# A change to a kernel

A Trainium2 kernel in raw Bass. Each change is traced through the code before it is run; then its result is given, and at the end why.

## The inputs

From the reference program:

~~~python
kernel_name = 'mk_dlrm_tower_d1_rec_r8_9b7a50'
~~~

The reference program's inputs, by name, type and shape:

~~~text
r_bottom_mlp_out: float32 [2048, 128]
ids: int32 [2048, 27]
tbl_0: float32 [1250, 128]
tbl_1: float32 [1250, 128]
tbl_2: float32 [125000, 128]
tbl_3: float32 [1250, 128]
tbl_4: float32 [1000, 128]
tbl_5: float32 [1250, 128]
tbl_6: float32 [12500, 128]
tbl_7: float32 [1000, 128]
tbl_8: float32 [1250, 128]
tbl_9: float32 [1000, 128]
tbl_10: float32 [1250, 128]
tbl_11: float32 [1000, 128]
tbl_12: float32 [1000, 128]
tbl_13: float32 [1250, 128]
tbl_14: float32 [1250, 128]
tbl_15: float32 [1000, 128]
tbl_16: float32 [1250, 128]
tbl_17: float32 [12500, 128]
tbl_18: float32 [12500, 128]
tbl_19: float32 [12500, 128]
tbl_20: float32 [1000, 128]
tbl_21: float32 [1250, 128]
tbl_22: float32 [12500, 128]
tbl_23: float32 [1250, 128]
tbl_24: float32 [1000, 128]
tbl_25: float32 [12500, 128]
tbl_26: float32 [12500, 128]
W_top1: float32 [607, 512]
b_top1: float32 [512]
W_top2: float32 [512, 256]
b_top2: float32 [256]
W_top3: float32 [256, 1]
~~~

## The kernel

This version passes the check below. Parts that the changes do not touch are left out, as marked.

~~~python
from contextlib import ExitStack
import concourse.bass as bass
from concourse import mybir
F32 = mybir.dt.float32
F32R = mybir.dt.float32r
I32 = mybir.dt.int32
U32 = mybir.dt.uint32
ALU = mybir.AluOpType
ACT = mybir.ActivationFunctionType
P = 128
QUADS = 4
QS = P // QUADS
HALF = 2 * P
BANK = 512
BANKS = 5
SELECTED = 10
SPAN = 8
RING = 5
TILE_SLOTS = 2
ID_SLOTS = 10
STAGE_OF = [0, 1, 2, 3, 0, 1, 2, 3, 0, 1]
def table_chunks(rows):
    chunks = -(-rows // P)
# ... lines 24 to 26 left out
def dlrm_tower(nc, bottom, ids, sel_ids, gather_tables, select_tables, w_top1, b_top1, w_top2, b_top2, w_top3, out):
    B, D = bottom.shape
    NGA, NSEL = len(gather_tables), len(select_tables)
    NF = NGA + NSEL
    HALVES = B // HALF
    TILES = 2 * HALVES
    PAIRS = NF * (NF - 1) // 2
    H1, H2 = w_top1.shape[1], w_top2.shape[1]
    M1, M2 = H1 // P, H2 // P
    QN = HALF // QUADS
    assert D == P and w_top1.shape[0] == D + PAIRS + D and NF < QS and M1 == 4 and M2 == 2
    NG = NF - 1
    PAIR_ROWS = [min(P, PAIRS - a) for a in range(0, PAIRS, P)]
    CH = len(PAIR_ROWS)
    X_ORDER = [CH] + list(reversed(range(CH)))
    ONES = PAIR_ROWS[-1]
    X_ROWS = PAIR_ROWS[:-1] + [ONES + 1, D]
    PACKS = []
    for f in range(1, NF):
        k, g = f * (f - 1) // 2, 0
        while g < f:
            n = min(f - g, P - k % P)
            PACKS.append((f, g, n, k // P, k % P))
# ... lines 50 to 59 stand in the diff
    shapes = sorted({t.shape[0] for t in select_tables})
    FOURS = []
    for rows in shapes:
        of_shape = [i for i in range(NSEL) if select_tables[i].shape[0] == rows]
# ... lines 64 to 66 left out
    CHUNKS = [table_chunks(t.shape[0])[1] for t in select_tables]
    CHUNK_AT = [sum(CHUNKS[:i]) for i in range(NSEL)]
    TWOS = [(four[a:a + 2], k, chunks) for four, k, chunks in FOURS for a in range(0, len(four), 2)]
    TWOS = TWOS[:1] + TWOS[-1:] + TWOS[1:-2] + [([i], k, chunks) for four, k, chunks in TWOS[-2:-1] for i in four]
# ... lines 71 to 76 left out
    SETS = [TWOS] + [FOURS] * (HALVES - 1)
    ONEHOTS = [[(j, c) for j, (_, _, chunks) in enumerate(sets) for c in range(chunks)] for sets in SETS]
    OH_AT = [sum(len(one) for one in ONEHOTS[:h]) for h in range(HALVES + 1)]
    ROW_IDS = sorted({c for _, _, c in FOURS})
    ROW_AT = {c: sum(x for x in ROW_IDS if x < c) for c in ROW_IDS}
    GRAMS = P // QUADS // SPAN
    TWO = QUADS // 2
    SIDE = P // 2
    ROWS = SIDE + TWO * NF
    COLS = TWO * NG
    def rows_behind(h, j):
        if h:
            return {len(FOURS) - 2: range(NGR - 1), len(FOURS) - 1: range(NGR - 1, NGR)}.get(j, range(0))
# ... lines 90 to 101 stand in the diff
        claim(*key)
        signal(*key)
    def take_select(h, j):
        for b in range(-(-len(SETS[h][j][0]) // 2)):
            claim("select", h, j, b)
    def take_rows(t, groups=range(NGR)):
# ... lines 108 to 124 stand in the diff
            take_rows(t, [g])
    take_gram(0)
    take_gram(1)
    take_select(1, 0)
    take_rows(2)
    take_select(1, 1)
    take_select(1, 2)
# ... lines 132 to 154 stand in the diff
    out_v = out.rearrange("(m s t b) one -> t m s (b one)", s=QUADS, t=2, b=QS)
    grams = nc.dram_tensor("grams", [TILES, QUADS, NF, NG, QS], F32, kind="Internal").ap()
    with ExitStack() as ctx:
        def sb(name, shape, dt=F32):
            return ctx.enter_context(nc.sbuf_tensor(name, shape, dt))
        def sem(name):
            return ctx.enter_context(nc.semaphore(name))
        ident = sb("ident", [P, P])
# ... lines 163 to 165 left out
        onehot = sb("onehot", [P, RING, 4 * HALF], F32R)
        tab_hi = sb("tab_hi", [P, sum(CHUNKS), D], F32R)
        tab_lo = sb("tab_lo", [P, sum(CHUNKS), D], F32R)
        emb = sb("emb", [P, TILE_SLOTS, NGA, D])
        embT = sb("embT", [P, 2, P, NF])
        inter = sb("inter", [P, COLS, QS])
        misc = sb("misc", [P, (CH + 1) * HALF])
        with nc.sbuf_tensor("raw_hi", [P, M1 + 2, HALF], F32) as raw_hi, nc.sbuf_tensor("raw_lo", [P, M1 + 2, HALF], F32) as raw_lo:
# ... lines 174 to 200 stand in the diff
        row_idf = ctx.enter_context(nc.psum_tensor("row_idf", [P, sum(ROW_IDS)], F32))
        gram = ctx.enter_context(nc.psum_tensor("gram", [P, 2, SPAN, SIDE], F32))
        hi_banks = gram[:, :, :, :].rearrange("p n q c -> p n (q c)")
        ids_loaded = [sem("ids_loaded_first"), sem("ids_loaded_second"), sem("ids_loaded_rest")]
        ids_bc_first = [sem(f"ids_bc_first_{j}") for j in range(len(TWOS))]
        ids_bc_loaded = [sem(f"ids_bc_loaded_{j}") for j in range(len(FOURS))]
        row_id_ready = sem("row_id_ready")
# ... lines 208 to 213 left out
        piece_hi = sem("piece_hi")
        w1_loaded = [sem(f"w1_loaded_{c}") for c in range(CH + 1)]
        w2_loaded = sem("w2_loaded")
        w1_bot_summed = sem("w1_bot_summed")
        w1_hi_ready = sem("w1_hi_ready")
        w1_split = sem("w1_split")
        ones_ready = sem("ones_ready")
# ... lines 221 to 226 stand in the diff
        onehot_used = sem("onehot_used")
        filled = sem("filled")
        freed = [sem(f"freed_{b}") for b in range(BANKS)]
        grammed = sem("grammed")
# ... lines 231 to 236 stand in the diff
        bot_loaded = sem("bot_loaded")
        bottom_hi_ready = sem("bottom_hi_ready")
        y_stored = sem("y_stored")
        block = ctx.enter_context(nc.Block())
        def bank(*key):
            return work[:, use[key][0], :]
        def is_filled(eng, *key):
            eng.wait_ge(filled, fill[key])
        def is_freed(eng, *key):
            eng.wait_ge(freed[use[key][0]], use[key][1] + 1)
        def freeing(*key):
            return freed[use[key][0]]
        def by_tile(*key):
            return bank(*key)[:, 0:HALF].rearrange("d (s t b) -> d t s b", s=QUADS, t=2)
        def load_packs_of_tile(eng, t, packs, loaded):
            at = t % 2 * QUADS
            for f, g, n, c, k in packs:
                eng.dma_start(packed[k:k + n, c, at * QS:(at + QUADS) * QS].rearrange("k (s n) -> k s n", s=QUADS),
                              grams[t, :, f, g:g + n, :].rearrange("s k n -> k s n")).then_inc(loaded[c], 16)
        def store_quads(eng, t, quads):
            for q in quads:
                row, col = q // TWO * SIDE + q % TWO * NF, q % TWO * NG
# ... lines 259 to 265 left out
        def _(sp):
# ... lines 267 to 275 left out
            for n, i in enumerate(TABLE_ORDER):
# ... lines 277 to 284 left out
                k, chunks = table_chunks(select_tables[i].shape[0])
# ... lines 286 to 300 left out
            for j, (four, _, _) in enumerate(FOURS):
                sp.wait_ge(onehot_ready, max(n for n, (two, _) in enumerate(ONEHOTS[0]) if SETS[0][two][0][0] in four) + 1)
                load_ids(1, j)
                if j == 0:
                    load_w1(X_ORDER[CH])
                    sp.dma_start(raw_w2[:, 1, :, :], w_top2.rearrange("(c p) n -> p c n", p=P)).then_inc(w2_loaded, 16)
            sp.wait_ge(table_hi, NSEL)
            sp.wait_ge(table_lo, len(PIECES))
            sp.dma_start(bot[:, :, :], bottom_v[0]).then_inc(bot_loaded, 16)
            for h in range(HALVES):
                if 0 < h < HALVES - 1:
# ... lines 312 to 332 stand in the diff
                    sp.wait_ge(ones_ready, 1)
                if h + 1 < HALVES:
                    load_packs(sp, h, PACKS, packs_loaded)
                else:
                    load_packs_of_tile(sp, 2 * h + 1, SP_PACKS, packs_loaded)
            is_freed(sp, "y", 0)
            sp.dma_start(out_v[0], y_rows[0:HALVES, :].rearrange("m (s b) -> m s b", s=QUADS)).then_inc(y_stored, 16)
            sp.wait_ge(y_stored, 32)
        @block.gpsimd
        def _(pool):
# ... lines 343 to 348 left out
            for t in range(TILES):
# ... lines 350 to 353 left out
                for g, features in enumerate(GROUPS):
                    if t >= TILE_SLOTS:
                        is_filled(pool, "rows", t - TILE_SLOTS, g)
                    for f in features:
                        pool.indirect_dma_start(
                            out=emb[:, t % TILE_SLOTS, f, :], out_offset=None, in_=gather_tables[f],
                            in_offset=bass.IndirectOffsetOnAxis(ap=ids_all[:, t % ID_SLOTS, f:f + 1].bitcast(U32), axis=0),
# ... lines 361 to 367 stand in the diff
        def _(pe):
            def take_bank(*key):
                b, n = use[key]
                if n:
                    pe.wait_ge(freed[b], n)
                return work[:, b, :]
            def select(h, j):
                four, k, chunks = SETS[h][j]
                banks = [take_bank("select", h, j, b) for b in range(-(-len(four) // 2))]
                for c in range(chunks):
                    at = OH_AT[h] + ONEHOTS[h].index((j, c))
                    pe.wait_ge(onehot_ready, at + 1)
                    for i, f in enumerate(four):
                        if h == 0 and c == 0:
                            pe.wait_ge(table_hi, TABLE_ORDER.index(f) + 1)
                        if h == 0 and c % PIECE == 0:
                            pe.wait_ge(table_lo, PIECE_AT[TABLE_ORDER.index(f), c] + 1)
                        out = banks[i // 2][:, i % 2 * HALF:(i % 2 + 1) * HALF]
                        for part in (tab_hi, tab_lo):
                            mm = nc.tensor.matmul(out, part[0:k, CHUNK_AT[f] + c, :], onehot[0:k, at % RING, i * HALF:(i + 1) * HALF],
                                                  start=(c == 0 and i % 2 == 0 and part is tab_hi),
                                                  stop=(c == chunks - 1 and part is tab_lo), skip_group_check=True)
                    mm.then_inc(onehot_used, 1)
            def rows(t, groups):
                for g in groups:
                    features = GROUPS[g]
                    pe.wait_ge(gathered[t % TILE_SLOTS][g], (t // TILE_SLOTS + 1) * 16 * len(features))
                    out = take_bank("rows", t, g)
                    for j, f in enumerate(features):
                        last = nc.tensor.transpose(out[:, j * P:(j + 1) * P], emb[:, t % TILE_SLOTS, f, :], ident[:, :])
                    last.then_inc(filled, 1)
            def products(t, us):
                for b, n in enumerate(upto["gram", t]):
                    pe.wait_ge(freed[b], n)
                for u in us:
                    n = t * GRAMS + u
                    if n >= 2:
                        pe.wait_ge(extracted, n - 1)
                    for q in range(SPAN):
                        a = (u * SPAN + q) * QUADS
                        for side in range(2):
                            two = tile_embT(t)[:, a + side * TWO:a + (side + 1) * TWO, :]
                            last = nc.tensor.matmul(gram[side * SIDE:side * SIDE + TWO * NF, n % 2, q, 0:COLS], two.rearrange("d s f -> d (s f)"),
                                                    two[:, :, 0:NG], start=True, stop=True)
                    last.then_inc(grammed, 1)
            def bottom_rows(h):
                pe.wait_ge(bot_loaded, (h + 1) * 16)
                out = take_bank("bottom", h)
# ... lines 416 to 460 stand in the diff
                select(0, j)
                for t, g in FIRST_ROWS[j]:
                    rows(t, [g])
            products(0, range(GRAMS))
            select(1, 0)
            products(1, range(GRAMS))
            rows(2, range(NGR))
            select(1, 1)
            select(1, 2)
            products(2, range(GRAMS))
# ... lines 471 to 497 stand in the diff
            is_filled(eng, "rows", t, g)
            copy(tile_embT(t)[:, :, f:f + k],
                 bank("rows", t, g)[:, 0:k * P].rearrange("d (f n) -> d n f", n=P)).then_inc(freeing("rows", t, g), 1)
        @block.vector
        def _(dve):
            dve.memset(ident[:, :], 0.0).then_inc(ident_zeroed, 1)
# ... lines 504 to 506 left out
            def split_piece(p):
                n, a, count = PIECES[p]
                i = TABLE_ORDER[n]
                rows = slice(CHUNK_AT[i] + a, CHUNK_AT[i] + a + count)
# ... lines 511 to 513 left out
            def one_hot(h, n):
                j, c = ONEHOTS[h][n]
                four, k, chunks = SETS[h][j]
                at = OH_AT[h] + n
# ... lines 518 to 527 left out
            def sum_w1_bottom():
                dve.wait_ge(w1_loaded[CH], 32)
                nc.vector.tensor_tensor(raw_w1[:, 1, CH, :], raw_w1[:, 1, CH, :], raw_w1[:, 0, CH, :], ALU.add).then_inc(w1_bot_summed, 1)
            def split_w1(c):
                k = X_ROWS[c]
                dve.wait_ge(w1_hi_ready, X_ORDER.index(c) + 1)
                nc.vector.tensor_tensor(w1_lo[0:k, c, :], raw_w1[0:k, 1, c, :], w1_hi[0:k, c, :].bitcast(F32), ALU.subtract).then_inc(w1_split, 1)
            def split_w2():
# ... lines 536 to 571 stand in the diff
                    for i in SETS[0][j][0]:
                        split_piece(PIECE_AT[TABLE_ORDER.index(i), c // PIECE * PIECE])
            for n in range(len(ONEHOTS[1])):
                if n == RING:
                    sum_w1_bottom()
                if n == 8 + RING:
# ... lines 578 to 580 left out
                    dve.wait_ge(table_hi, NSEL)
                    dve.memset(packed[ONES // QS * QS:ONES + 1, CH - 1, :], 1.0).then_inc(ones_ready, 1)
                one_hot(1, n)
            split_bottom(0)
# ... lines 585 to 605 stand in the diff
                n, a, count = PIECES[p]
                act.wait_ge(table_staged[STAGE_OF[n]], 32 * STAGE_OF[:n + 1].count(STAGE_OF[n]))
                if p >= 2:
                    act.wait_ge(table_lo, p - 1)
                nc.scalar.copy(hi_banks[0:K, p % 2, 0:count * D].bitcast(F32R), stage[STAGE_OF[n]][0:K, a * D:(a + count) * D]).then_inc(piece_hi, 1)
            def round_table(n):
                i = TABLE_ORDER[n]
                rows = slice(CHUNK_AT[i], CHUNK_AT[i] + CHUNKS[i])
                nc.scalar.copy(tab_hi[0:K, rows, :].rearrange("p c d -> p (c d)"), stage[STAGE_OF[n]][0:K, 0:CHUNKS[i] * D]).then_inc(table_hi, 1)
            def round_first(j):
                for p in PIECES_OF[j][:2]:
                    round_piece(p)
                round_table(PIECES[PIECES_OF[j][0]][0])
            def round_others(j):
                if len(TWOS[j][0]) > 1:
# ... lines 621 to 630 stand in the diff
                    act.wait_ge(w1_bot_summed, 1)
                else:
                    act.wait_ge(w1_loaded[c], 32 if c == CH - 1 else 16)
                nc.scalar.copy(w1_hi[0:k, c, :], raw_w1[0:k, 1, c, :]).then_inc(w1_hi_ready, 1)
            def round_w2():
                act.wait_ge(w2_loaded, 16)
                nc.scalar.copy(w2_hi[:, :, :].rearrange("p c n -> p (c n)"), raw_w2[:, 1, :, :].rearrange("p c n -> p (c n)")).then_inc(w2_hi_ready, 1)
            def select_out(h, j):
                four, k, chunks = SETS[h][j]
                act.wait_ge(onehot_used, OH_AT[h] + max(x for x, one in enumerate(ONEHOTS[h]) if one[0] == j) + 1)
                for b in range(-(-len(four) // 2)):
                    two = four[2 * b:2 * b + 2]
                    f, n = NGA + two[0], len(two)
                    chosen = bank("select", h, j, b)[:, 0:n * HALF].rearrange("d (f i p) -> d i p f", f=n, p=P)
                    if h == 1:
                        nc.scalar.copy(tile_embT(2)[:, :, f:f + n], chosen[:, 0, :, :])
                        nc.scalar.copy(tile_embT(3)[:, :, f:f + n], chosen[:, 1, :, :]).then_inc(freeing("select", h, j, b), 1)
                    else:
                        nc.scalar.copy(embT[:, :, :, f:f + n], chosen).then_inc(freeing("select", h, j, b), 1)
            def extract(t, u):
                n = t * GRAMS + u
                act.wait_ge(grammed, n + 1)
                if t:
                    act.wait_ge(stored, 16 * QUADS * t)
                nc.scalar.copy(inter[0:ROWS, :, u * SPAN:(u + 1) * SPAN],
# ... lines 656 to 662 stand in the diff
                    k = X_ROWS[c]
                    act.wait_ge(packs_loaded[c], 16 * PACKS_OF[c] * (h + 1))
# ... lines 665 to 687 stand in the diff
            def rows_all(t):
                for g in range(NGR):
                    rows_out(act, nc.scalar.copy, t, g)
            def extract_all(t):
                for u in range(GRAMS):
                    extract(t, u)
            round_first(0)
            round_others(0)
            round_first(1)
            for j in range(len(TWOS)):
                if j + 1 < len(TWOS):
                    round_others(j + 1)
# ... lines 700 to 707 stand in the diff
            for c in X_ORDER:
                round_w1(c)
            round_w2()
# ... lines 711 to 714 left out
            select_out(1, 2)
            extract_all(2)
            round_bottom(0)
# ... lines 718 to 751 stand in the diff
            act.dma_start(out_v[1], y_rows[HALVES:, :].rearrange("m (s b) -> m s b", s=QUADS)).then_inc(y_stored, 16)
NF = 27
D = 128
def kernel(**inputs):
# ... lines 756 to 761 left out
    def take(name, a):
        a = _np.ascontiguousarray(a)
        arrays[f"in_{name}"] = a
        return nc.dram_tensor(f"in_{name}", a.shape, _mybir.dt.from_np(a.dtype), kind="ExternalInput").ap()
# ... lines 766 to 771 left out
    at = [D + a * (a - 1) // 2 + b for a, b in pairs]
# ... lines 773 to 785 left out
~~~

## The check

Each version is built for the chip and then run in the instruction-level simulator with its race detector on. The run must end, and the outputs must be finite and agree with the reference within bounds. A version can fail by a data race, a semaphore race, a deadlock, NaN or inf, wrong values, a read of memory that it has not written, or a refusal by the build. The simulator fills memory that was never written with NaN and refuses most reads of bytes that still belong to an earlier tile.

## Change 1, to the kernel above

~~~diff
--- before.py
+++ after.py
@@ -50,10 +50,11 @@
             k, g = k + n, g + n
     PACKS.sort(key=lambda pack: -pack[3])
     PACKS_OF = [len([pack for pack in PACKS if pack[3] == c]) for c in range(CH)]
-    POOL_PACKS = PACKS[5::6]
+    POOL_PACKS = PACKS[2::5]
     SP_PACKS, ACT_PACKS = [[pack for pack in PACKS if pack not in POOL_PACKS][n::2] for n in range(2)]
-    EARLY_PACKS = [PACKS[n::2] for n in range(2)]
-    POOL_PACKS_OF, EARLY_POOL_OF = [[len([pack for pack in packs if pack[3] == c]) for c in range(CH)] for packs in (POOL_PACKS, EARLY_PACKS[1])]
+    EARLY_POOL, EARLY_ACT = PACKS[1::4], PACKS[3::8]
+    EARLY_SP = [pack for pack in PACKS if pack not in EARLY_POOL + EARLY_ACT]
+    POOL_PACKS_OF, EARLY_POOL_OF = [[len([pack for pack in packs if pack[3] == c]) for c in range(CH)] for packs in (POOL_PACKS, EARLY_POOL)]
     assert CH == 3
     NGR = -(-NGA // 4)
     GROUPS = [list(range(g * NGA // NGR, (g + 1) * NGA // NGR)) for g in range(NGR)]
@@ -90,12 +91,16 @@
         return range(0)
     FIRST_ROWS = [[], [(0, 0)], [(0, 1), (0, 2)], [(0, 3), (0, 4)], [(1, 0), (1, 1)], [(1, 2), (1, 3), (1, 4)]]
     assert len(TWOS) == len(FIRST_ROWS) and NGR == 5 and len(FOURS) == 3 and HALVES > 3
+    TAIL = TILES - 3
+    LAST_ROWS = [range(0, 2), range(2, NGR - 1), range(NGR - 1, NGR)]
     SET_START = [four[0] for four, _, _ in TWOS]
-    use, fill, used, upto = {}, {}, [0] * BANKS, {}
+    use, fill, used, upto, embedded = {}, {}, [0] * BANKS, {}, [0] * BANKS
     def claim(*key):
         n = use["next"] = use.get("next", -1) + 1
         use[key] = (n % BANKS, used[n % BANKS])
         used[n % BANKS] += 1
+        if key[0] in ("select", "rows"):
+            embedded[n % BANKS] = used[n % BANKS]
     def signal(*key):
         fill[key] = len(fill) + 1
     def take(*key):
@@ -108,17 +113,7 @@
         for g in groups:
             take("rows", t, g)
     def take_gram(t):
-        upto["gram", t] = list(used)
-    def take_mlp(h, *layers):
-        for layer in layers:
-            for m in range({"mlp1": 2, "mlp2": M2, "mlp3": 1}[layer]):
-                take(layer, h, m)
-    def claim_mlp1(h):
-        for m in range(2):
-            claim("mlp1", h, m)
-    def signal_mlp1(h):
-        for m in range(2):
-            signal("mlp1", h, m)
+        upto["gram", t] = list(embedded)
     for j in range(len(TWOS)):
         take_select(0, j)
         for t, g in FIRST_ROWS[j]:
@@ -132,23 +127,48 @@
     take_gram(2)
     take("bottom", 0)
     take_rows(3)
+    take("mlp1", 0)
+    take("mlp1", 1)
+    take("turn", 0)
     take_gram(3)
-    take_mlp(0, "mlp1")
-    take("bottom", 1)
+    take("mlp2", 0)
     for h in range(2, HALVES):
-        for j in range(len(SETS[h])):
-            take_select(h, j)
-            take_rows(2 * h, rows_behind(h, j))
-        take("bottom", h)
+        b, a, last = 2 * h - 3, 2 * h - 2, h + 1 == HALVES
+        take_select(h, 0)
+        take_select(h, 1)
+        take_rows(2 * h, rows_behind(h, 1))
+        take("turn", b)
+        take_select(h, 2)
+        take_rows(2 * h, rows_behind(h, 2))
+        take("mlp2", b)
+        take("bottom", h - 1)
         take_gram(2 * h)
-        take_mlp(h - 2, "mlp2", "mlp3")
-        take_rows(2 * h + 1)
-        take_gram(2 * h + 1)
-        take_mlp(h - 1, "mlp1")
-    claim_mlp1(HALVES - 1)
-    take_mlp(HALVES - 2, "mlp2", "mlp3")
-    signal_mlp1(HALVES - 1)
-    take_mlp(HALVES - 1, "mlp2", "mlp3")
+        if last:
+            take("mlp1", a)
+            take("bottom", h)
+            take_rows(2 * h + 1, LAST_ROWS[0])
+            take("turn", a)
+            take_rows(2 * h + 1, LAST_ROWS[1])
+            take("mlp2", a)
+            take_rows(2 * h + 1, LAST_ROWS[2])
+            take_gram(2 * h + 1)
+        else:
+            take_rows(2 * h + 1)
+            take("mlp1", a)
+            take("mlp1", a + 1)
+            take("turn", a)
+            take_gram(2 * h + 1)
+            take("mlp2", a)
+    take("mlp1", TILES - 3)
+    take("turn", TILES - 3)
+    take("mlp1", TILES - 2)
+    take("mlp2", TILES - 3)
+    claim("mlp1", TILES - 1)
+    take("turn", TILES - 2)
+    take("mlp2", TILES - 2)
+    signal("mlp1", TILES - 1)
+    take("turn", TILES - 1)
+    take("mlp2", TILES - 1)
     take("y", 0)
     ids_v = ids.rearrange("(n p) f -> p n f", p=P)
     bottom_v = bottom.rearrange("(m b p) d -> m p b d", b=HALF // P, p=P)
@@ -174,27 +194,38 @@
             pass
         with nc.sbuf_tensor("embT_third", [P, P, NF], F32) as embT_third:
             pass
-        with (nc.sbuf_tensor("raw_x", [P, 2, M1 + 2, HALF], F32), nc.sbuf_tensor("raw_h2", [P, M2, HALF], F32), nc.sbuf_tensor("raw_w1", [P, 2, CH + 1, H1], F32) as raw_w1,
+        with (nc.sbuf_tensor("raw_x", [P, 2, M1 + 2, HALF], F32), nc.sbuf_tensor("raw_bc", [P, 2, H2], F32), nc.sbuf_tensor("raw_w1", [P, 2, CH + 1, H1], F32) as raw_w1,
               nc.sbuf_tensor("raw_w2", [P, 2, M1, H2], F32) as raw_w2):
             pass
         x_hi = sb("x_hi", [P, M1 + 2, HALF], F32R)
         x_lo = sb("x_lo", [P, M1 + 2, HALF], F32R)
-        h2 = sb("h2", [P, M2, HALF])
+        b2_bc = sb("b2_bc", [P, H2])
+        w3_bc = sb("w3_bc", [P, H2])
         w1_hi = sb("w1_hi", [P, CH + 1, H1], F32R)
         w1_lo = sb("w1_lo", [P, CH + 1, H1], F32R)
         w2_hi = sb("w2_hi", [P, M1, H2], F32R)
         w2_lo = sb("w2_lo", [P, M1, H2], F32R)
-        small = sb("small", [P, 2 * M2])
-        w3, b2 = small[:, 0:M2], small[:, M2:2 * M2]
-        assert P * NF <= 2 * (M1 + 2) * HALF + M2 * HALF
+        assert P * NF <= 2 * (M1 + 2) * HALF + 2 * H2
         y = row_id[:, 0:TILES].bitcast(F32)
         y_rows = misc[0:TILES, CH * HALF:CH * HALF + P]
         packed = misc[:, 0:CH * HALF].rearrange("p (c n) -> p c n", c=CH)
         bot = misc[:, CH * HALF:(CH + 1) * HALF].rearrange("p (b d) -> p b d", d=D)
-        PAIRS_AT, ODD_AT, H1_AT = 2, M1 + 1, [3, 4, 1, 2]
+        BOTTOM_AT, PAIRS_AT, H1_AT = 0, 1, M1
         stage = [misc, inter[:, :, :].rearrange("p c n -> p (c n)")] + [raw[:, 1:, :].rearrange("p c n -> p (c n)") for raw in (raw_hi, raw_lo)]
         assert max(CHUNKS) * D <= min(COLS * QS, (M1 + 1) * HALF) and D * (HALF // P) == HALF and CH == 3 and len(TABLE_ORDER) == len(STAGE_OF)
         assert all(CHUNKS[i] * D <= (CH + 1) * HALF for n, i in enumerate(TABLE_ORDER) if STAGE_OF[n] == 0)
+        def h1_raw(t):
+            return emb[:, 0, (t - TAIL) * M1:(t - TAIL + 1) * M1, :].rearrange("p c d -> p (c d)") if t >= TAIL else raw_hi[:, H1_AT:, :].rearrange("p c n -> p (c n)")
+        def h1_hi(t):
+            return onehot[:, t - TAIL, 0:H1] if t >= TAIL else x_hi[:, H1_AT:, :].rearrange("p c n -> p (c n)")
+        def h1_lo(t):
+            return onehot[:, t - TAIL, H1:2 * H1] if t >= TAIL else x_lo[:, H1_AT:, :].rearrange("p c n -> p (c n)")
+        def scaled(t):
+            return emb[:, 0, 3 * M1 + (t - TAIL - 1) * M2:3 * M1 + (t - TAIL) * M2, :].rearrange("p c d -> p (c d)") if t > TAIL else raw_lo[:, H1_AT, :]
+        def bottom_hi(h):
+            return onehot[:, RING - 1, 0:HALF] if h + 1 == HALVES else x_hi[:, BOTTOM_AT, :]
+        def bottom_lo(h):
+            return onehot[:, RING - 1, HALF:2 * HALF] if h + 1 == HALVES else x_lo[:, BOTTOM_AT, :]
         def tile_embT(t):
             return embT_third if t == 2 else embT[:, 0 if t == 3 else t % 2, :, :]
         work = ctx.enter_context(nc.psum_tensor("work", [P, BANKS, BANK], F32))
@@ -221,6 +252,7 @@
         w2_hi_ready = sem("w2_hi_ready")
         w2_split = sem("w2_split")
         h1_hi_ready = sem("h1_hi_ready")
+        y_ready = sem("y_ready")
         weights_loaded = sem("weights_loaded")
         gathered = [[sem(f"gathered_{t}_{g}") for g in range(NGR)] for t in range(TILE_SLOTS)]
         onehot_ready = sem("onehot_ready")
@@ -231,6 +263,7 @@
         extracted = sem("extracted")
         stored = sem("stored")
         packs_loaded = [sem(f"packs_loaded_{c}") for c in range(CH)]
+        packs_early = [sem(f"packs_early_{c}") for c in range(CH)]
         packs_pool = [sem(f"packs_pool_{c}") for c in range(CH)]
         packed_hi_ready = sem("packed_hi_ready")
         packed_split = sem("packed_split")
@@ -312,21 +345,20 @@
                     sp.wait_ge(onehot_ready, OH_AT[h + 1])
                     for j in range(len(FOURS)):
                         load_ids(h + 1, j)
+                if h:
+                    is_filled(sp, "bottom", h - 1)
+                    sp.dma_start(bot[:, :, :], bottom_v[h]).then_inc(bot_loaded, 16)
                 store(2 * h)
                 if 2 * h + 2 == TILES - ID_SLOTS:
                     is_filled(sp, "rows", 2 * h + 1, NGR - 1)
                     sp.dma_start(ids_all[:, 0:2 * h + 2, :], ids_v[:, ID_SLOTS:, :]).then_inc(ids_loaded[2], 16)
-                if 0 < h < HALVES - 1:
-                    n = h if h > 1 else 0
-                    is_filled(sp, "bottom", n)
-                    sp.dma_start(bot[:, :, :], bottom_v[n + 1]).then_inc(bot_loaded, 16)
+                if h == 1:
+                    for row, wide in ((b_top2, b2_bc), (w_top3.rearrange("n one -> (n one)"), w3_bc)):
+                        sp.dma_start(wide[:, :], row.rearrange("(o n) -> o n", o=1).to_broadcast([P, H2])).then_inc(weights_loaded, 16)
                 if h + 1 == HALVES:
                     sp.wait_ge(packed_split, CH * h)
-                    load_packs_of_tile(sp, 2 * h, EARLY_PACKS[0], packs_loaded)
+                    load_packs_of_tile(sp, 2 * h, EARLY_SP, packs_early)
                 store(2 * h + 1)
-                if h == 1:
-                    is_filled(sp, "bottom", 1)
-                    sp.dma_start(bot[:, :, :], bottom_v[2]).then_inc(bot_loaded, 16)
                 if 0 < h < HALVES - 1:
                     sp.wait_ge(packed_split, CH * h)
                 elif h == 0:
@@ -361,7 +393,7 @@
                         ).then_inc(gathered[t % TILE_SLOTS][g], 16)
             pool.wait_ge(packed_split, CH * (HALVES - 1))
             pool.wait_ge(stored, 16 * QUADS * (TILES - 1))
-            load_packs_of_tile(pool, TILES - 2, EARLY_PACKS[1], packs_pool)
+            load_packs_of_tile(pool, TILES - 2, EARLY_POOL, packs_pool)
             pool.wait_ge(stored, 16 * QUADS * TILES)
             load_packs_of_tile(pool, TILES - 1, POOL_PACKS, packs_pool)
         @block.tensor
@@ -416,45 +448,40 @@
                 for b in range(HALF // P):
                     last = nc.tensor.transpose(out[:, b * P:(b + 1) * P], bot[:, b, :], ident[:, :])
                 last.then_inc(filled, 1)
-            def mlp1(h, chunks=X_ORDER):
-                if h == 0:
+            def mlp1(t, chunks=X_ORDER):
+                h, side = t // 2, slice(t % 2 * P, (t % 2 + 1) * P)
+                if t == 0:
                     pe.wait_ge(w1_split, CH + 1)
-                blocks = [(take_bank if X_ORDER[0] in chunks else bank)("mlp1", h, m // 2)[:, m % 2 * HALF:(m % 2 + 1) * HALF] for m in range(M1)]
+                out = (take_bank if X_ORDER[0] in chunks else bank)("mlp1", t)
                 for c in chunks:
-                    n = X_ORDER.index(c)
-                    k, at = X_ROWS[c], h % 2 * ODD_AT if c == CH else PAIRS_AT + c
+                    n, k = X_ORDER.index(c), X_ROWS[c]
                     if c == CH:
                         is_freed(pe, "bottom", h)
+                        hi, lo = bottom_hi(h)[:, side], bottom_lo(h)[:, side]
                     else:
-                        pe.wait_ge(packed_split, h * CH + n)
-                    for m, out in enumerate(blocks):
-                        cols = slice(m * P, (m + 1) * P)
-                        nc.tensor.matmul(out, w1_hi[0:k, c, cols], x_hi[0:k, at, :], start=(n == 0 and m % 2 == 0), stop=False, skip_group_check=True)
-                        nc.tensor.matmul(out, w1_hi[0:k, c, cols], x_lo[0:k, at, :], start=False, stop=False, skip_group_check=True)
-                        last = nc.tensor.matmul(out, w1_lo[0:k, c, cols], x_hi[0:k, at, :], start=False, stop=(n == CH), skip_group_check=True)
-                        if n == CH and m % 2:
-                            last.then_inc(filled, 1)
-            def mlp2(h):
-                if h == 0:
-                    pe.wait_ge(weights_loaded, 16 * 2)
+                        pe.wait_ge(packed_split, h * CH + n if h + 1 < HALVES else (h + t % 2) * CH + n)
+                        hi, lo = x_hi[0:k, PAIRS_AT + c, side], x_lo[0:k, PAIRS_AT + c, side]
+                    nc.tensor.matmul(out, hi, w1_hi[0:k, c, :], start=(n == 0), stop=False, skip_group_check=True)
+                    nc.tensor.matmul(out, hi, w1_lo[0:k, c, :], start=False, stop=False, skip_group_check=True)
+                    last = nc.tensor.matmul(out, lo, w1_hi[0:k, c, :], start=False, stop=(n == CH), skip_group_check=True)
+                if X_ORDER[-1] in chunks:
+                    last.then_inc(filled, 1)
+            def turn(t):
+                is_freed(pe, "mlp1", t)
+                out = take_bank("turn", t)
+                for c in range(M1):
+                    last = nc.tensor.transpose(out[:, c * P:(c + 1) * P], h1_raw(t)[:, c * P:(c + 1) * P], ident[:, :])
+                last.then_inc(filled, 1)
+            def mlp2(t):
+                if t == 0:
                     pe.wait_ge(w2_split, 1)
-                for m in range(M2):
-                    out = take_bank("mlp2", h, m)[:, 0:HALF]
-                    for c in range(M1):
-                        if m == 0:
-                            is_freed(pe, "mlp1", h, c // 2)
-                        cols, at = slice(m * P, (m + 1) * P), H1_AT[c]
-                        nc.tensor.matmul(out, w2_hi[:, c, cols], x_hi[:, at, :], start=(c == 0), stop=False)
-                        nc.tensor.matmul(out, w2_hi[:, c, cols], x_lo[:, at, :], start=False, stop=False)
-                        last = nc.tensor.matmul(out, w2_lo[:, c, cols], x_hi[:, at, :], start=False, stop=(c == M1 - 1))
-                    last.then_inc(filled, 1)
-            def mlp3(h):
-                out = take_bank("mlp3", h, 0)
-                for c in range(M2):
-                    is_freed(pe, "mlp2", h, c)
-                    for t in range(HALF // P):
-                        last = nc.tensor.matmul(out[:, t:t + 1], h2[:, c, t * P:(t + 1) * P], w3[:, c:c + 1],
-                                                start=(c == 0 and t == 0), stop=(c == M2 - 1), skip_group_check=True)
+                out = take_bank("mlp2", t)[:, 0:H2]
+                is_freed(pe, "turn", t)
+                for c in range(M1):
+                    hi, lo = h1_hi(t)[:, c * P:(c + 1) * P], h1_lo(t)[:, c * P:(c + 1) * P]
+                    nc.tensor.matmul(out, hi, w2_hi[:, c, :], start=(c == 0), stop=False)
+                    nc.tensor.matmul(out, hi, w2_lo[:, c, :], start=False, stop=False)
+                    last = nc.tensor.matmul(out, lo, w2_hi[:, c, :], start=False, stop=(c == M1 - 1))
                 last.then_inc(filled, 1)
             pe.wait_ge(ident_ready, 1)
             for j in range(len(TWOS)):
@@ -471,27 +498,49 @@
             bottom_rows(0)
             rows(3, range(NGR))
             mlp1(0)
+            mlp1(1)
+            turn(0)
             products(3, range(GRAMS))
-            bottom_rows(1)
+            mlp2(0)
             for h in range(2, HALVES):
-                for j in range(len(FOURS)):
-                    select(h, j)
-                    rows(2 * h, rows_behind(h, j))
-                bottom_rows(h)
-                mlp2(h - 2)
+                b, a = 2 * h - 3, 2 * h - 2
+                select(h, 0)
+                select(h, 1)
+                rows(2 * h, rows_behind(h, 1))
+                turn(b)
+                select(h, 2)
+                rows(2 * h, rows_behind(h, 2))
+                mlp2(b)
+                bottom_rows(h - 1)
                 products(2 * h, range(GRAMS))
-                mlp3(h - 2)
-                rows(2 * h + 1, range(NGR))
-                mlp1(h - 1)
-                products(2 * h + 1, range(GRAMS))
-            mlp1(HALVES - 1, X_ORDER[:1])
-            mlp2(HALVES - 2)
-            mlp3(HALVES - 2)
-            mlp1(HALVES - 1, X_ORDER[1:])
-            mlp2(HALVES - 1)
-            mlp3(HALVES - 1)
+                if h + 1 < HALVES:
+                    rows(2 * h + 1, range(NGR))
+                    mlp1(a)
+                    mlp1(a + 1)
+                    turn(a)
+                    products(2 * h + 1, range(GRAMS))
+                    mlp2(a)
+            mlp1(TILES - 4)
+            bottom_rows(HALVES - 1)
+            rows(TILES - 1, LAST_ROWS[0])
+            turn(TILES - 4)
+            rows(TILES - 1, LAST_ROWS[1])
+            mlp2(TILES - 4)
+            rows(TILES - 1, LAST_ROWS[2])
+            products(TILES - 1, range(GRAMS))
+            mlp1(TILES - 3)
+            mlp1(TILES - 1, X_ORDER[:1])
+            turn(TILES - 3)
+            mlp1(TILES - 2)
+            mlp2(TILES - 3)
+            turn(TILES - 2)
+            mlp1(TILES - 1, X_ORDER[1:2])
+            mlp2(TILES - 2)
+            mlp1(TILES - 1, X_ORDER[2:])
+            turn(TILES - 1)
+            mlp2(TILES - 1)
             out = take_bank("y", 0)
-            is_freed(pe, "mlp3", HALVES - 1, 0)
+            pe.wait_ge(y_ready, TILES)
             nc.tensor.transpose(out[0:TILES, 0:P], y, ident[:, :]).then_inc(filled, 1)
         def rows_out(eng, copy, t, g):
             f, k = GROUPS[g][0], len(GROUPS[g])
@@ -536,36 +585,55 @@
                 dve.wait_ge(w2_hi_ready, 1)
                 nc.vector.tensor_tensor(w2_lo[:, :, :].rearrange("p c n -> p (c n)"), raw_w2[:, 1, :, :].rearrange("p c n -> p (c n)"),
                                         w2_hi[:, :, :].bitcast(F32).rearrange("p c n -> p (c n)"), ALU.subtract).then_inc(w2_split, 1)
-            def split_h1(h):
-                for b in range(M1 // 2):
-                    at = H1_AT[2 * b]
-                    dve.wait_ge(h1_hi_ready, h * (M1 // 2) + b + 1)
-                    nc.vector.scalar_tensor_tensor(out=x_lo[:, at:at + 2, :].rearrange("p m n -> p (m n)"), in0=bank("mlp1", h, b), scalar=0.0,
-                                                   in1=x_hi[:, at:at + 2, :].bitcast(F32).rearrange("p m n -> p (m n)"),
-                                                   op0=ALU.max, op1=ALU.subtract).then_inc(freeing("mlp1", h, b), 1)
-            def relu2_last():
-                h = HALVES - 2
-                for m in range(M2):
-                    is_filled(dve, "mlp2", h, m)
-                    nc.vector.tensor_scalar(h2[:, m, :], bank("mlp2", h, m)[:, 0:HALF], b2[:, m:m + 1], 0.0, ALU.add, ALU.max).then_inc(freeing("mlp2", h, m), 1)
-            def round_last(c):
-                h, k = HALVES - 1, X_ROWS[c]
-                is_filled(dve, "mlp2", h - 1, M2 - 1)
-                dve.wait_ge(packs_loaded[c], 16 * (PACKS_OF[c] * (h + 2) - POOL_PACKS_OF[c] - EARLY_POOL_OF[c]))
-                dve.wait_ge(packs_pool[c], 16 * (POOL_PACKS_OF[c] + EARLY_POOL_OF[c]))
-                nc.vector.tensor_copy(x_hi[0:k, PAIRS_AT + c, :], packed[0:k, c, :]).then_inc(packed_hi_ready, 1)
+            def split_h1(t):
+                dve.wait_ge(h1_hi_ready, t + 1)
+                if 0 < t < TAIL:
+                    dve.wait_ge(y_ready, t)
+                nc.vector.tensor_tensor(h1_lo(t), bank("turn", t), h1_hi(t).bitcast(F32), ALU.subtract).then_inc(freeing("turn", t), 1)
+            def add_b2(t):
+                if t == 0:
+                    dve.wait_ge(weights_loaded, 16 * 2)
+                if t:
+                    dve.wait_ge(y_ready, t)
+                is_filled(dve, "mlp2", t)
+                nc.vector.tensor_tensor(scaled(t), bank("mlp2", t)[:, 0:H2], b2_bc[:, :], ALU.add).then_inc(freeing("mlp2", t), 1)
+            def result(t):
+                at = t % 2 * HALVES + t // 2
+                is_freed(dve, "mlp2", t)
+                nc.vector.scalar_tensor_tensor(out=scaled(t), in0=scaled(t), scalar=0.0, in1=w3_bc[:, :], op0=ALU.max, op1=ALU.mult,
+                                               accum_out=y[:, at:at + 1]).then_inc(y_ready, 1)
+            def round_last(t, c):
+                side, k = slice(t % 2 * P, (t % 2 + 1) * P), X_ROWS[c]
+                is_filled(dve, "mlp1", t - 2)
+                if t + 1 < TILES:
+                    dve.wait_ge(packs_early[c], 16 * (PACKS_OF[c] - EARLY_POOL_OF[c]))
+                    dve.wait_ge(packs_pool[c], 16 * EARLY_POOL_OF[c])
+                else:
+                    dve.wait_ge(packs_loaded[c], 16 * (PACKS_OF[c] * HALVES - POOL_PACKS_OF[c]))
+                    dve.wait_ge(packs_pool[c], 16 * (EARLY_POOL_OF[c] + POOL_PACKS_OF[c]))
+                nc.vector.tensor_copy(x_hi[0:k, PAIRS_AT + c, side], packed[0:k, c, side]).then_inc(packed_hi_ready, 1)
+            def relu_last(t):
+                is_filled(dve, "mlp1", t)
+                nc.vector.tensor_scalar(h1_raw(t), bank("mlp1", t), 0.0, None, ALU.max).then_inc(freeing("mlp1", t), 1)
+            def round_h1_last(t):
+                is_filled(dve, "turn", t)
+                nc.vector.tensor_copy(h1_hi(t), bank("turn", t)).then_inc(h1_hi_ready, 1)
+            def split_packed_last(t, chunks):
+                side = slice(t % 2 * P, (t % 2 + 1) * P)
+                for c in chunks:
+                    n, k = X_ORDER[1:].index(c), X_ROWS[c]
+                    round_last(t, c)
+                    dve.wait_ge(packed_hi_ready, (HALVES - 1 + t % 2) * CH + n + 1)
+                    nc.vector.tensor_tensor(x_lo[0:k, PAIRS_AT + c, side], packed[0:k, c, side], x_hi[0:k, PAIRS_AT + c, side].bitcast(F32), ALU.subtract).then_inc(packed_split, 1)
             def split_packed(h):
                 for n, c in enumerate(X_ORDER[1:]):
-                    if h + 1 == HALVES:
-                        round_last(c)
                     k = X_ROWS[c]
                     dve.wait_ge(packed_hi_ready, h * CH + n + 1)
                     nc.vector.tensor_tensor(x_lo[0:k, PAIRS_AT + c, :], packed[0:k, c, :], x_hi[0:k, PAIRS_AT + c, :].bitcast(F32), ALU.subtract).then_inc(packed_split, 1)
             def split_bottom(h):
-                at = h % 2 * ODD_AT
                 dve.wait_ge(bottom_hi_ready, h + 1)
-                nc.vector.tensor_tensor(x_lo[:, at, :].rearrange("d (t s b) -> d t s b", t=2, s=QUADS), by_tile("bottom", h),
-                                        x_hi[:, at, :].bitcast(F32).rearrange("d (t s b) -> d t s b", t=2, s=QUADS), ALU.subtract).then_inc(freeing("bottom", h), 1)
+                nc.vector.tensor_tensor(bottom_lo(h).rearrange("d (t s b) -> d t s b", t=2, s=QUADS), by_tile("bottom", h),
+                                        bottom_hi(h).bitcast(F32).rearrange("d (t s b) -> d t s b", t=2, s=QUADS), ALU.subtract).then_inc(freeing("bottom", h), 1)
             for n, (j, c) in enumerate(ONEHOTS[0]):
                 one_hot(0, n)
                 if c % PIECE == PIECE - 1 or c == SETS[0][j][2] - 1:
@@ -585,21 +653,44 @@
             split_packed(0)
             for g in range(1, NGR, 2):
                 rows_out(dve, nc.vector.tensor_copy, 3, g)
+            split_h1(0)
             for h in range(2, HALVES):
+                b, a = 2 * h - 3, 2 * h - 2
                 for n in range(len(ONEHOTS[h])):
                     if n == RING:
-                        if h == 2:
-                            split_bottom(1)
-                        split_h1(h - 2)
+                        add_b2(b - 1)
                     one_hot(h, n)
-                split_bottom(h)
+                result(b - 1)
+                split_h1(b)
+                split_bottom(h - 1)
                 split_packed(h - 1)
-                for g in range(1, NGR, 2):
-                    rows_out(dve, nc.vector.tensor_copy, 2 * h + 1, g)
-            split_h1(HALVES - 2)
-            relu2_last()
-            split_packed(HALVES - 1)
-            split_h1(HALVES - 1)
+                add_b2(b)
+                result(b)
+                if h + 1 < HALVES:
+                    for g in range(1, NGR, 2):
+                        rows_out(dve, nc.vector.tensor_copy, 2 * h + 1, g)
+                    split_h1(a)
+            split_bottom(HALVES - 1)
+            rows_out(dve, nc.vector.tensor_copy, TILES - 1, 1)
+            split_h1(TILES - 4)
+            rows_out(dve, nc.vector.tensor_copy, TILES - 1, 3)
+            add_b2(TILES - 4)
+            result(TILES - 4)
+            split_packed_last(TILES - 2, X_ORDER[1:])
+            relu_last(TILES - 3)
+            round_h1_last(TILES - 3)
+            split_h1(TILES - 3)
+            relu_last(TILES - 2)
+            add_b2(TILES - 3)
+            result(TILES - 3)
+            split_packed_last(TILES - 1, X_ORDER[1:2])
+            split_h1(TILES - 2)
+            split_packed_last(TILES - 1, X_ORDER[2:])
+            add_b2(TILES - 2)
+            result(TILES - 2)
+            split_h1(TILES - 1)
+            add_b2(TILES - 1)
+            result(TILES - 1)
         @block.scalar
         def _(act):
             def round_piece(p):
@@ -621,10 +712,6 @@
                     round_table(PIECES[PIECES_OF[j][-1]][0])
                 for p in PIECES_OF[j][2:]:
                     round_piece(p)
-            def load_small():
-                with nc.allow_non_contiguous_dma(reason="a few hundred elements"):
-                    act.dma_start(w3[:, :], w_top3.rearrange("(c p) one -> p (c one)", p=P)).then_inc(weights_loaded, 16)
-                    act.dma_start(b2[:, :], b_top2.rearrange("(c p) -> p c", p=P)).then_inc(weights_loaded, 16)
             def round_w1(c):
                 k = X_ROWS[c]
                 if c == CH:
@@ -656,7 +743,7 @@
                                gram[0:ROWS, n % 2, :, 0:COLS].rearrange("f q g -> f g q")).then_inc(extracted, 1)
             def round_packed(h):
                 if h:
-                    is_filled(act, "mlp2", h - 1, M2 - 1)
+                    is_filled(act, "mlp1", 2 * h - 1)
                 else:
                     act.wait_ge(ones_ready, 1)
                 for c in X_ORDER[1:]:
@@ -665,23 +752,17 @@
                     nc.scalar.copy(x_hi[0:k, PAIRS_AT + c, :], packed[0:k, c, :]).then_inc(packed_hi_ready, 1)
             def round_bottom(h):
                 is_filled(act, "bottom", h)
-                if h > 1:
-                    is_filled(act, "mlp1", h - 2, 1)
-                nc.scalar.copy(x_hi[:, h % 2 * ODD_AT, :].rearrange("d (t s b) -> d t s b", t=2, s=QUADS), by_tile("bottom", h)).then_inc(bottom_hi_ready, 1)
-            def relu1(h):
-                for b in range(M1 // 2):
-                    at = H1_AT[2 * b]
-                    is_filled(act, "mlp1", h, b)
-                    nc.scalar.activation(x_hi[:, at:at + 2, :].rearrange("p m n -> p (m n)"), bank("mlp1", h, b), ACT.Relu).then_inc(h1_hi_ready, 1)
-            def relu2(h, ms=range(M2)):
-                if h == 0:
-                    act.wait_ge(weights_loaded, 16 * 2)
-                for m in ms:
-                    is_filled(act, "mlp2", h, m)
-                    nc.scalar.activation(h2[:, m, :], bank("mlp2", h, m)[:, 0:HALF], ACT.Relu, bias=b2[:, m:m + 1]).then_inc(freeing("mlp2", h, m), 1)
-            def result(h):
-                is_filled(act, "mlp3", h, 0)
-                nc.scalar.copy(y.rearrange("p (t m) -> p t m", t=2)[:, :, h], bank("mlp3", h, 0)[:, 0:HALF // P]).then_inc(freeing("mlp3", h, 0), 1)
+                if 0 < h < HALVES - 1:
+                    is_filled(act, "mlp1", 2 * h - 1)
+                nc.scalar.copy(bottom_hi(h).rearrange("d (t s b) -> d t s b", t=2, s=QUADS), by_tile("bottom", h)).then_inc(bottom_hi_ready, 1)
+            def relu1(t):
+                if 0 < t < TAIL:
+                    is_filled(act, "mlp2", t - 1)
+                is_filled(act, "mlp1", t)
+                nc.scalar.activation(h1_raw(t), bank("mlp1", t), ACT.Relu).then_inc(freeing("mlp1", t), 1)
+            def round_h1(t):
+                is_filled(act, "turn", t)
+                nc.scalar.copy(h1_hi(t), bank("turn", t)).then_inc(h1_hi_ready, 1)
             def rows_even(t):
                 for g in range(0, NGR, 2):
                     rows_out(act, nc.scalar.copy, t, g)
@@ -700,8 +781,6 @@
                 select_out(0, j)
                 if j + 2 < len(TWOS):
                     round_first(j + 2)
-                elif j + 2 == len(TWOS):
-                    load_small()
                 for t, g in FIRST_ROWS[j]:
                     rows_out(act, nc.scalar.copy, t, g)
             extract_all(0)
@@ -718,34 +797,46 @@
             round_packed(0)
             rows_even(3)
             relu1(0)
+            round_h1(0)
             extract_all(3)
-            round_bottom(1)
             for h in range(2, HALVES):
+                b, a = 2 * h - 3, 2 * h - 2
                 act.wait_ge(grammed, 2 * h * GRAMS)
-                for j in range(len(FOURS)):
-                    select_out(h, j)
-                    for g in rows_behind(h, j):
-                        rows_out(act, nc.scalar.copy, 2 * h, g)
-                round_bottom(h)
+                relu1(b)
+                select_out(h, 0)
+                select_out(h, 1)
+                for g in rows_behind(h, 1):
+                    rows_out(act, nc.scalar.copy, 2 * h, g)
+                round_h1(b)
+                select_out(h, 2)
+                for g in rows_behind(h, 2):
+                    rows_out(act, nc.scalar.copy, 2 * h, g)
+                round_bottom(h - 1)
                 round_packed(h - 1)
-                for u in range(GRAMS):
-                    extract(2 * h, u)
-                    if u < M2:
-                        relu2(h - 2, [u])
-                result(h - 2)
-                rows_even(2 * h + 1)
-                relu1(h - 1)
-                extract_all(2 * h + 1)
+                extract_all(2 * h)
+                if h + 1 < HALVES:
+                    rows_even(2 * h + 1)
+                    relu1(a)
+                    round_h1(a)
+                    extract_all(2 * h + 1)
             last = HALVES - 1
+            relu1(TILES - 4)
+            round_bottom(last)
+            rows_out(act, nc.scalar.copy, TILES - 1, 0)
+            round_h1(TILES - 4)
+            rows_out(act, nc.scalar.copy, TILES - 1, 2)
+            rows_out(act, nc.scalar.copy, TILES - 1, 4)
+            act.wait_ge(packed_split, CH * last)
+            act.wait_ge(stored, 16 * QUADS * (TILES - 1))
+            load_packs_of_tile(act, TILES - 2, EARLY_ACT, packs_early)
+            extract_all(TILES - 1)
             act.wait_ge(extracted, TILES * GRAMS)
             store_quads(act, TILES - 1, range(TWO, QUADS))
-            act.wait_ge(packed_split, CH * last)
             act.wait_ge(stored, 16 * QUADS * TILES)
             load_packs_of_tile(act, TILES - 1, ACT_PACKS, packs_loaded)
-            result(last - 1)
-            relu1(last)
-            relu2(last)
-            result(last)
+            round_h1(TILES - 2)
+            relu1(TILES - 1)
+            round_h1(TILES - 1)
             is_filled(act, "y", 0)
             nc.scalar.copy(y_rows, bank("y", 0)[0:TILES, 0:P]).then_inc(freeing("y", 0), 1)
             is_freed(act, "y", 0)
~~~

### Trace

1. The hunks in order:
   - Pack lists: `POOL_PACKS` becomes `PACKS[2::5]`, and the early tile is split into `EARLY_POOL`, `EARLY_ACT` and `EARLY_SP`.
   - Bank plan: `embedded` replaces `used` in `take_gram`, and claims are now per tile for `mlp1`, `turn`, `mlp2`.
   - SBUF: `h2` and `small` go, `b2_bc` and `w3_bc` come. `h1_raw`, `h1_hi`, `h1_lo`, `scaled`, `bottom_hi/lo` alias x, raw, emb and onehot.
   - Semaphores: `y_ready` and `packs_early` are new; `packs_pool` stays.
   - SP: bottom loads move, broadcast loads are added, early packs go to `packs_early`.
   - Pool: early list on `packs_pool`, then the last list on `packs_pool`.
   - PE: `mlp1(t)`, `turn(t)`, `mlp2(t)`, new order.
   - DVE and ACT: matching evacuations, with a new tail.

2. Pack lists. `PACKS[1::4]` takes indices 1, 5, 9, 13, 17, 21, 25 and `PACKS[3::8]` takes 3, 11, 19, 27. They are disjoint, and `EARLY_SP` is the remainder, so each pack is loaded once. The `packs_early[c]` total is `16 * (PACKS_OF[c] - EARLY_POOL_OF[c])`, which is the DVE wait. `packs_loaded[c]` gets HALVES-1 full sets plus the last set without the pool's share: `PACKS_OF[c] * HALVES - POOL_PACKS_OF[c]`, also the wait. The totals agree.

3. Does `embedded` let a gram start too early? `products` must see every evacuation into embT. Each bank's uses are freed in sequence because `take_bank` waits for `freed[b], n`. Waiting for the count at the last select or rows claim covers every earlier one. Closed.

4. Bank order in the tail. The claims run mlp1 T-3, turn T-3, mlp1 T-2, mlp2 T-3, mlp1 T-1 (T = TILES): five consecutive, hence five different banks. PE opens mlp1 T-1 early, directly after mlp1 T-3. The previous user of that bank is the claim five back, rows(T-1, group 4), freed by ACT before `extract_all(TILES-1)`. Its `signal` comes after mlp2 T-2, and PE finishes `mlp1(TILES-1, X_ORDER[2:])` after `mlp2(TILES-2)`. The `filled` numbers match.

5. Aliases. `raw_hi` and `raw_lo` are allocated and released before `x_hi` and `x_lo`, so `h1_raw(t)` and `h1_hi(t)` share x_hi blocks 4 and 5 for t < T-3. `round_h1` waits for turn(t) to be filled, so the raw bytes have been read. `relu1(t)` waits for mlp2(t-1), the last reader of h1_hi. `split_h1(t)` waits for `y_ready` t before it overwrites `scaled(t-1)` in x_lo. These close.

6. embT_third needs 128*27 = 3456 elements; x_hi, x_lo and the two broadcast rows give 3072 + 512 = 3584. It therefore overlaps b2_bc and w3_bc. SP loads them at h == 1 after `store(2)`, which follows extraction of tile 2, unless the left-out body of `store` differs. A value before the load is not read, since `add_b2(0)` waits for `weights_loaded` 32.

7. Tail aliases. `h1_raw(T-3..T-1)` uses emb slot 0, features 0 to 11, and `scaled(T-2)`, `scaled(T-1)` use 12 to 15, while NGA is 27 - 10 = 17. Tile T-2's rows were transposed before mlp1(T-3) on PE, and the write waits for that fill. Onehot slots 0 to 2 and 4 are written after all selects. 2*H1 = 1024 = 4*HALF, so the width fits.

8. Same-engine DVE dependences. `result` waits `is_freed(dve, "mlp2", t)`, the increment of `add_b2`. `split_h1(T-3)` waits `h1_hi_ready` T-2, which includes the DVE's own rounding. The Trainium skill's VectorE page says DRAIN alone does not make such a read safe; here each has a semaphore. Does `h1_hi_ready` with two incrementing engines race? ACT's `round_h1(TILES-2)` needs turn(T-2), which needs `relu_last(TILES-2)`, issued after the DVE's wait. Ordered.

9. Early tile data. `round_last(T-2, c)` overwrites side 0 after mlp1(T-4), the last reader of side 0; T-1 waits for mlp1(T-3). `packed_hi_ready` reaches CH*(HALVES-1) from ACT and then comes from DVE only. PE waits `(h + t % 2) * CH + n`, equal to the split counts.

10. Deadlock in the middle trip, h = 3: b = 3, a = 4. PE turn(3) needs relu1(3), which needs mlp2(2), issued in the prior trip. mlp2(3) needs split_h1(3), which needs result(2), and that needs add_b2(2) on the filled mlp2(2). SP loads bottom 3 after bottom 2 fills. No cycle. In the tail, the early packs need stored 16*QUADS*(T-1), extracted in the loop; `products(T-1)` needs DVE groups 1 and 3, evacuated before the DVE blocks on packs. No cycle.

11. `packs_pool`. Pool issues `load_packs_of_tile(pool, TILES - 2, EARLY_POOL, packs_pool)`, waits `stored, 16 * QUADS * TILES`, then issues `load_packs_of_tile(pool, TILES - 1, POOL_PACKS, packs_pool)`. Formerly the printed DVE wait was for the sum of both lists. Now DVE first executes `dve.wait_ge(packs_pool[c], 16 * EARLY_POOL_OF[c])` for tile T-2, a partial count. Can the later list's increments meet it?

12. What orders the second list behind the early one? Only `stored`. It counts grams stores, and needs extract(T-1), products(T-1), and the DVE evacuations of rows groups 1 and 3. All of these precede `split_packed_last(TILES - 2, ...)` in DVE order. ACT waits for `stored` and issues its own early loads, but waits on no completion in `packs_pool`. PE reaches products(T-1) before mlp1(T-3). So nothing in the chain requires that the early pool loads have landed or that DVE has passed its wait.

13. Does queue order close it? The Trainium skill's DMA page says a DMA's semaphore counts up to 16 engines finishing independently, and that with two DMAs in flight on one semaphore a wait can pass before the first has landed. It also says DMAs on one queue are not ordered in completion. A `POOL_PACKS` DMA of chunk c can thus supply some of the 16*EARLY_POOL_OF[c], and `tensor_copy` of side 0 could read bytes still in flight. SP and ACT received a separate `packs_early`; the pool did not.

14. Other shared counts. `bot_loaded` adds a load only after the previous bottom was transposed. `stored` for tile T-1 follows a wait for T-1 complete tiles. `weights_loaded` is waited for at its total. `packs_early` is waited for at its total. Only `packs_pool` has a partial wait with later unordered increments.

15. Weighing. The bank plan, aliases and counts close. The fault is the partial wait on `packs_pool[c]`, which increments of the tile T-1 loads can also satisfy. On a usual schedule the early loads land long before and values would be right, so the ordering check is what should object, as a semaphore race ahead of any data symptom. The forecast is a failure by semaphore race. The remaining doubt is whether the detector treats one Pool queue as ordered.

Verdict before the run: it fails with a semaphore race (chance of passing: 22 in 100).

### Result

The version failed with a semaphore race.

~~~text
SemaphoreRace: Pool (I-1386) increments semaphore 166:packs_pool_2 from 16 to 32 and is not ordered after DVE (I-6008)'s wait for it >= 16, which can be met by Pool (I-1378) (incremented it to 16) and also by this update: on hardware the wait may pass after either.
~~~

## Trying a fix

Steps 11 to 13 found this. Semaphore 166 is `packs_pool_2`: I-1378 is the early load, I-1386 the `POOL_PACKS` load, and I-6008 the partial wait for 16. The early list needs its own counter.

~~~diff
--- before.py
+++ after.py
@@ -266,4 +266,5 @@
         packs_early = [sem(f"packs_early_{c}") for c in range(CH)]
         packs_pool = [sem(f"packs_pool_{c}") for c in range(CH)]
+        packs_pool_early = [sem(f"packs_pool_early_{c}") for c in range(CH)]
         packed_hi_ready = sem("packed_hi_ready")
         packed_split = sem("packed_split")
@@ -394,5 +395,5 @@
             pool.wait_ge(packed_split, CH * (HALVES - 1))
             pool.wait_ge(stored, 16 * QUADS * (TILES - 1))
-            load_packs_of_tile(pool, TILES - 2, EARLY_POOL, packs_pool)
+            load_packs_of_tile(pool, TILES - 2, EARLY_POOL, packs_pool_early)
             pool.wait_ge(stored, 16 * QUADS * TILES)
             load_packs_of_tile(pool, TILES - 1, POOL_PACKS, packs_pool)
@@ -608,8 +609,8 @@
                 if t + 1 < TILES:
                     dve.wait_ge(packs_early[c], 16 * (PACKS_OF[c] - EARLY_POOL_OF[c]))
-                    dve.wait_ge(packs_pool[c], 16 * EARLY_POOL_OF[c])
+                    dve.wait_ge(packs_pool_early[c], 16 * EARLY_POOL_OF[c])
                 else:
                     dve.wait_ge(packs_loaded[c], 16 * (PACKS_OF[c] * HALVES - POOL_PACKS_OF[c]))
-                    dve.wait_ge(packs_pool[c], 16 * (EARLY_POOL_OF[c] + POOL_PACKS_OF[c]))
+                    dve.wait_ge(packs_pool[c], 16 * POOL_PACKS_OF[c])
                 nc.vector.tensor_copy(x_hi[0:k, PAIRS_AT + c, side], packed[0:k, c, side]).then_inc(packed_hi_ready, 1)
             def relu_last(t):
~~~

Each Pool list now has its own counters, and DVE waits for the full total of each, so no later increment can meet either wait. The copies still follow both sets of loads. Three more semaphores are needed; the message's number 166 suggests room below 256. The remaining risk is a second fault in the rewritten tail that this race hid, though its other shared counts appear ordered. A pass is likely. Chance of passing: 85 in 100.

The patched version passed the check.

The run confirms that separate counters clear the semaphore race in the simulator; the patched version was not run on a chip. It cures the fault: each list's total now belongs to its own wait, no order is added, and the change keeps its early Pool loads. It gives up three semaphores.

## Why change 1 failed

Rule: an increment that a wait does not count, but that could help to meet it in place of a counted one, must be ordered after that wait, or after the increments that the wait counted; ordered after neither, it races. Here the message shows one ordered after neither. The earlier kernel waited once on `packs_pool[c]`, for the sum of both lists, which no later increment follows.

A chip could be harmed: engines finish independently, so `tensor_copy` could read `packed` before it lands. That damage is not run.

The trace in hindsight. Steps 11 to 13 decided it, and these points of theirs hold: the partial wait, the missing order through `stored`, and the fact that one queue does not order completions. One sentence of step 12 is too wide: of the things it lists, only the evacuations of row groups 1 and 3 precede `split_packed_last(TILES - 2, ...)` in DVE order, since `products` runs on PE and `extract` on ACT. Its conclusion stands, because none of them waits for the DVE to pass its partial wait. The result settles the doubt left in step 15: the checker does not take one Pool queue as ordering these increments. Step 15's "the early loads land long before" is a guess about timing; the message shows only that I-1378 had raised the count to 16 when I-1386 raised it to 32. Step 6 leaned on the left-out body of `store` and said so; step 14's account of `stored` for the last tile also touches that unseen body, though the printed `extract` wait supports it. The patched version keeps the bank plan, aliases and tail order of steps 3 to 10 and passes, which agrees with their closures in the simulator.

To carry over. When a wait counts only part of a semaphore's increments, as when one wait for the total of several DMA lists is split in two, check that each increment it does not count, but that could help to meet it, is ordered after the wait or after the increments that it counts. Otherwise add such an order, wait for the total, or count the lists on separate semaphores, even when they share one queue.
